# A change to a kernel

A Trainium2 kernel in Tile for eight cores. Each change is traced through the code before it is run; then its result is given, and at the end why.

## The inputs

From the reference program:

~~~python
kernel_name = 'mk_conv_seq_d1_conv_nchw512_aa349c'
_drawn_inputs = setup_float32
def setup_float32(seed: int = 0):
    np.random.seed(seed)
    _w = jnp.asarray
    def _rec_inputs():
        import jax
        import jax.numpy as jnp
        _gk = jax.random.key(0)
        x = -0.000125 + 0.9999 * jax.random.normal(jax.random.fold_in(_gk, 1), (4, 512, 128, 128), jnp.float32)
        return x
    x = _rec_inputs()
    def _L0_conv_setup():
        import jax, jax.numpy as jnp
        import numpy as np
        DIM = 512
        NB = 8
        BS = DIM // NB
        MODES = (64, 33)
        LAM = 0.01
        B, H, W = (4, 128, 128)
        def _complex_linear(zr, zi, wr, wi, br, bi):
            yr = jnp.einsum('bhwni,nij->bhwnj', zr, wr) - jnp.einsum('bhwni,nij->bhwnj', zi, wi) + br
            yi = jnp.einsum('bhwni,nij->bhwnj', zr, wi) + jnp.einsum('bhwni,nij->bhwnj', zi, wr) + bi
            return (yr, yi)
        def _softshrink(y, lam):
            return jnp.sign(y) * jnp.maximum(jnp.abs(y) - lam, 0.0)
        key = jax.random.key(0)
        ks = jax.random.split(key, 10)
        f32 = jnp.float32
        return {'x': jax.random.normal(ks[0], (B, DIM, H, W), dtype=f32), 'w1_real': jax.random.normal(ks[1], (NB, BS, BS), dtype=f32) * 0.02, 'w1_imag': jax.random.normal(ks[2], (NB, BS, BS), dtype=f32) * 0.02, 'b1_real': jax.random.normal(ks[3], (NB, BS), dtype=f32) * 0.02, 'b1_imag': jax.random.normal(ks[4], (NB, BS), dtype=f32) * 0.02, 'w2_real': jax.random.normal(ks[5], (NB, BS, BS), dtype=f32) * 0.02, 'w2_imag': jax.random.normal(ks[6], (NB, BS, BS), dtype=f32) * 0.02, 'b2_real': jax.random.normal(ks[7], (NB, BS), dtype=f32) * 0.02, 'b2_imag': jax.random.normal(ks[8], (NB, BS), dtype=f32) * 0.02, 'fuse_w': jax.random.normal(ks[9], (DIM, DIM), dtype=f32) * 0.02}
    _L0_conv_all = _L0_conv_setup()
    _L0_conv_in = {k: v for k, v in _L0_conv_all.items() if k in ('w1_real', 'w1_imag', 'b1_real', 'b1_imag', 'w2_real', 'w2_imag', 'b2_real', 'b2_imag', 'fuse_w', )}
    del _L0_conv_all
    return {
        "x": x,
        "L0_conv_w1_real": _L0_conv_in["w1_real"],
        "L0_conv_w1_imag": _L0_conv_in["w1_imag"],
        "L0_conv_b1_real": _L0_conv_in["b1_real"],
        "L0_conv_b1_imag": _L0_conv_in["b1_imag"],
        "L0_conv_w2_real": _L0_conv_in["w2_real"],
        "L0_conv_w2_imag": _L0_conv_in["w2_imag"],
        "L0_conv_b2_real": _L0_conv_in["b2_real"],
        "L0_conv_b2_imag": _L0_conv_in["b2_imag"],
        "L0_conv_fuse_w": _L0_conv_in["fuse_w"],
    }
def setup_float32(seed=0):
    import zlib
    import numpy as np
    out = dict(_drawn_inputs(seed))
    spreads = {}
    factors = {'L0_conv_w1_real': 8.0,
     'L0_conv_w1_imag': 8.0,
     'L0_conv_b1_real': 8.0,
     'L0_conv_b1_imag': 8.0,
     'L0_conv_w2_real': 8.0,
     'L0_conv_w2_imag': 8.0,
     'L0_conv_b2_real': 8.0,
     'L0_conv_b2_imag': 8.0}
    for name, (base, spread) in spreads.items():
        noise = np.random.default_rng([zlib.crc32(name.encode()), seed]).standard_normal(out[name].shape)
        drawn = base * np.exp(spread * noise) if base else spread * noise
        out[name] = jnp.asarray(drawn.astype(out[name].dtype))
    for name, factor in factors.items():
        out[name] = (out[name] * factor).astype(out[name].dtype)
    return out
def setup_inputs():
    return {k: jnp.asarray(v).astype(jnp.bfloat16) for k, v in setup_float32(0).items()}
~~~

## The kernel

This version passes the check below.

~~~python
from contextlib import ExitStack
import numpy as np
import ml_dtypes
from concourse import bass, mybir
from concourse.libnrt import PhysicalAddress, get_dma_mask_from_physical, logical_to_physical_core_id
ET = mybir.EngineType
ACT = mybir.ActivationFunctionType
ALU = mybir.AluOpType
BF = mybir.dt.bfloat16
F32 = mybir.dt.float32
GROUP = [list(range(8))]
LAM = 0.01
KW, KH = 33, 64
KWP = 5
def input_shard_spec():
    blk = (("core_a", "core_b", "hbm"), None, None)
    bias = (("core_a", "core_b", "hbm"), None)
    return {
        "L0_conv_w1_real": blk, "L0_conv_w1_imag": blk, "L0_conv_w2_real": blk, "L0_conv_w2_imag": blk,
        "L0_conv_b1_real": bias, "L0_conv_b1_imag": bias, "L0_conv_b2_real": bias, "L0_conv_b2_imag": bias,
    }
def _tables():
    n = np.arange(128)
    s = 1.0 / np.sqrt(128.0)
    th = 2 * np.pi * np.outer(n, np.arange(KH)) / 128
    tw = 2 * np.pi * np.outer(n, np.arange(KW)) / 128
    fh = np.concatenate([np.cos(th), -np.sin(th)], 1) * s
    fh2 = np.concatenate([np.concatenate([fh[p::2], fh[p::2]], 0) for p in (0, 1)], 1)
    fw = np.concatenate([np.cos(tw), np.sin(tw)], 1) * s
    ident = np.eye(128)
    c, i = np.cos(th).T * s, np.sin(th).T * s
    gri = np.concatenate([np.concatenate([c, -i], 0), np.concatenate([i, c], 0)], 1)
    gir = np.concatenate([np.concatenate([-i, c], 0), np.concatenate([c, i], 0)], 1)
    iw = np.zeros((128, 128))
    for kw in range(KW):
        a = (1.0 if kw == 0 else 2.0) * s
        iw[10 + 2 * kw] = a * np.cos(tw[:, kw])
        iw[11 + 2 * kw] = -a * np.sin(tw[:, kw])
    return np.concatenate([fh2, fw, ident, gri, gir, iw], 1).astype(ml_dtypes.bfloat16)
def _phys(arm, rank):
    return logical_to_physical_core_id(arm.logical - arm.logical % 8 + rank, arm.node_id_4)
def kernel(tc, ins, outs):
    nc = tc.nc
    out = outs[0]
    x = ins["x"]
    tab_d = nc.inline_tensor(_tables(), name="tab")
    zero_d = nc.inline_tensor(np.zeros((10, 8192), ml_dtypes.bfloat16), name="zero")
    with ExitStack() as es:
        pool = lambda name, bufs, **k: es.enter_context(tc.tile_pool(name=name, bufs=bufs, **k))
        const = pool("const", 1)
        p_t1 = pool("t1", 1)
        p_ck = pool("ck", 2)
        p_ex = pool("ex", 1)
        p_mine = pool("mine", 7)
        ps_a = pool("psa", 5, space=bass.MemoryType.PSUM)
        ps_o = pool("pso", 3, space=bass.MemoryType.PSUM)
        tab = const.tile([128, tab_d.shape[1]], BF, name="tabs")
        fh, cw, sw, ident = tab[:, 0:256], tab[:, 256:289], tab[:, 289:322], tab[:, 322:450]
        gri, gir, iw = tab[:, 450:706], tab[:, 706:962], tab[0:80, 962:1090]
        xa = const.tile([128, 32, 2, 128], BF, name="xa")
        xs_t = [const.tile([128, 4, 2048], BF, name=f"xs{i}") for i in range(2)]
        tok = const.tile([128, 32], BF, name="tok")
        ntok = [0]
        stage = const.tile([128, 2048], BF, name="stage")
        NS = 6
        slots_t = [const.tile([128, 7, 512], BF, name=f"slots{i}") for i in range(NS)]
        dr_t = [const.tile([128, 8, KWP * KH], BF, name=f"dr{i}") for i in range(2)]
        gd_t = [const.tile([80, 16, 512], BF, name=f"gd{i}") for i in range(2)]
        def load_xa(b, n, g0, g1, buf=xa):
            w = 32 // n
            for arm in tc.SwitchCoreId([ET.SP], n=128):
                for g in range(g0, g1):
                    for half in range(2):
                        c0 = 64 * (arm.logical % 8) + 32 * half + w * g
                        nc.sync.dma_start(
                            out=buf[64 * half:64 * half + 64, w * g:w * g + w, :, :].rearrange("p c r w -> p c (r w)"),
                            in_=x[b, c0:c0 + w, :, :].rearrange("c (p r) w -> p c (r w)", r=2))
        def load_xs(b):
            for arm in tc.SwitchCoreId([ET.SP], n=128):
                h0 = 16 * (arm.logical % 8)
                for ct in range(0, 4, 2):
                    nc.sync.dma_start(
                        out=xs_t[b % 2][:, ct:ct + 2, :],
                        in_=x[b, 128 * ct:128 * ct + 256, h0:h0 + 16, :].rearrange("(t c) h w -> c t (h w)", t=2))
        def mark():
            t = ntok[0]
            ntok[0] += 1
            nc.vector.memset(tok[:, t:t + 1], 0.0)
            return t
        def piece(kind, b, p):
            buf = xa if kind == "xa" else xs_t[b % 2]
            for arm in tc.SwitchCoreId([ET.Pool], n=128):
                rank = arm.logical % 8
                if rank == 0:
                    continue
                if kind == "xa":
                    for half in range(2):
                        c0 = rank * 64 + 32 * half + 8 * p
                        nc.gpsimd.dma_start(
                            out=buf[64 * half:64 * half + 64, 8 * p:8 * p + 8, :, :].rearrange("p c r w -> p c (r w)"),
                            in_=x[b, c0:c0 + 8, :, :].rearrange("c (p r) w -> p c (r w)", r=2))
                else:
                    nc.gpsimd.dma_start(
                        out=buf[:, p, :], in_=x[b, 128 * p:128 * p + 128, 16 * rank:16 * rank + 16, :].rearrange("c h w -> c (h w)"))
        feeds = []
        def feed_credit(kind, b, n=1):
            f = len(feeds)
            t = mark()
            feeds.append((kind, b, n))
            buf = xa if kind == "xa" else xs_t[b % 2]
            first = 1
            for arm in tc.SwitchCoreId([ET.Pool], n=128):
                if arm.logical % 8 == 0:
                    masks = [get_dma_mask_from_physical(int(arm) % 128, _phys(arm, k)) for k in range(first, first + 4)]
                    total = sum(bin(m).count("1") for m in masks)
                    for i, m in enumerate(masks):
                        pa = PhysicalAddress.from_phys(_phys(arm, first + i), node_id=arm.node_id_4)
                        cc.remote_sem_update(s_fcredit[f], pid=pa.pnc, routing_id=pa.rid, release=[tok[:, t:t + 1]] if i == 0 else [],
                                             dma_engine_mask=m, local_sem=l_fcredit)
                    cc.wait_inc(l_fcredit, total, block_collective=True)
                    total = sum(bin(get_dma_mask_from_physical(p, int(arm) % 128)).count("1") for p in [_phys(arm, k) for k in range(first, first + 4)])
                    cc.wait_inc(s_feed[f], n * total, acquire=[buf[:]])
                q = arm.logical % 8 - first
                if not 0 <= q < 4:
                    continue
                if kind == "xa":
                    for half in range(2):
                        c0 = 32 * half + 8 * q
                        nc.gpsimd.dma_start(
                            out=stage[64 * half:64 * half + 64, :].rearrange("p (c f) -> p c f", c=8),
                            in_=x[b, c0:c0 + 8, :, :].rearrange("c (p r) w -> p c (r w)", r=2))
                else:
                    nc.gpsimd.dma_start(out=stage[:], in_=x[b, 128 * q:128 * q + 128, 0:16, :].rearrange("c h w -> c (h w)"))
        def feed(part=0):
            f = len(feeds) - 1
            kind, b, n = feeds[f]
            buf = xa if kind == "xa" else xs_t[b % 2]
            first = 1
            for arm in tc.SwitchCoreId([ET.Pool], n=128):
                rank = arm.logical % 8
                here, root = int(arm) % 128, _phys(arm, 0)
                q = rank - first
                mine = 0 <= q < 4
                if mine:
                    mask = get_dma_mask_from_physical(here, root)
                    back = get_dma_mask_from_physical(root, here)
                    if part == 0:
                        cc.wait_inc(s_fcredit[f], bin(back).count("1"), block_collective=True)
                    pa = PhysicalAddress.from_phys(root, node_id=arm.node_id_4)
                    if kind == "xa":
                        cs = slice(8 // n * part, 8 // n * (part + 1))
                        src = stage[:].rearrange("p (c r w) -> p c r w", c=8, r=2)[:, cs, :, :]
                        dst = buf[:, 8 * q + cs.start:8 * q + cs.stop, :, :]
                    else:
                        cs = slice(2048 // n * part, 2048 // n * (part + 1))
                        src, dst = stage[:, cs], buf[:, q, cs]
                    cc.remote_dma(dst, src, remote_sem=s_feed[f], pid=pa.pnc, routing_id=pa.rid, dma_engine_mask=mask, local_sem=l_feed[f])
        def feed_settle():
            f = len(feeds) - 1
            first = 1
            for arm in tc.SwitchCoreId([ET.Pool], n=128):
                if 0 <= arm.logical % 8 - first < 4:
                    mask = get_dma_mask_from_physical(int(arm) % 128, _phys(arm, 0))
                    cc.wait_inc(l_feed[f], feeds[f][2] * bin(mask).count("1"), acquire_for_writing=[stage[:]], block_collective=True)
        flip = [0]
        def evict(o, i):
            flip[0] ^= 1
            if flip[0]:
                nc.scalar.copy(out=o, in_=i)
            else:
                nc.vector.tensor_copy(o, i)
        es.enter_context(tc.manual_schedule(engines={ET.PE, ET.Activation, ET.DVE, ET.SP, ET.Pool}))
        cc = es.enter_context(tc.collective(
            replica_groups=GROUP, shared_outs=[t[:] for t in slots_t + dr_t + gd_t + xs_t + [xa, tok]], sems=8 * NS + 34))
        left = list(cc.sems)
        take = lambda n: [left.pop(0) for _ in range(n)]
        s_data = [take(7) for _ in range(NS)]
        s_credit, s_x1, s_x2 = take(NS), take(4), take(8)
        l_data, l_x, s_feed, s_fcredit = take(6), take(2), take(4), take(4)
        l_credit, l_fcredit = take(1)[0], take(1)[0]
        l_feed = take(4)
        BL = nc.gpsimd.remote_dma_broadcast_local_sem_inc
        open_x, open_g = [], []
        def settle_g():
            while open_g:
                src = open_g.pop()
                if src is None:
                    continue
                for arm in tc.SwitchCoreId([ET.Pool], n=128):
                    if arm.logical % 8:
                        cc.wait_inc(l_x[1], BL * src[1], acquire_for_writing=[src[0][:]], block_collective=True)
        def settle_x():
            while open_x:
                sem, src = open_x.pop()
                cc.wait_inc(sem, BL, acquire_for_writing=[src], block_collective=True)
        warm = const.tile([128, 1], F32, name="warm")
        nc.vector.memset(warm[:], 0.0)
        nc.scalar.activation(warm[:], warm[:], ACT.Gelu)
        nc.sync.dma_start(out=tab[:, 0:256], in_=tab_d[:, 0:256])
        gs0 = p_ex.tile([128, KWP * 2, 512], BF, name="gs")
        early = gs0[:, 0:8, :].rearrange("p a (c r w) -> p (a c) r w", c=2, r=2)
        load_xa(0, 4, 0, 2, early)
        load_xa(0, 4, 2, 4)
        nc.sync.dma_start(out=tab[:, 256:1090], in_=tab_d[:, 256:1090])
        fwt = [stage[:, 1024 * t:1024 * t + 1024].rearrange("p (t c) -> p t c", t=2) for t in range(2)]
        for t in range(2):
            nc.sync.dma_start(out=fwt[t], in_=ins["L0_conv_fuse_w"][256 * t:256 * t + 256, :].rearrange("(t p) c -> p t c", p=128))
        w1 = const.tile([128, 128], BF, name="w1")
        w2 = const.tile([128, 128], BF, name="w2")
        bb = const.tile([128, 2], BF, name="bb")
        for col, r, i in ((0, "L0_conv_b1_real", "L0_conv_b1_imag"), (1, "L0_conv_b2_real", "L0_conv_b2_imag")):
            nc.gpsimd.dma_start(out=bb[0:64, col:col + 1], in_=ins[r][0, :].unsqueeze(1))
            nc.gpsimd.dma_start(out=bb[64:128, col:col + 1], in_=ins[i][0, :].unsqueeze(1))
        for q, w, r, i in ((nc.gpsimd, w1, "L0_conv_w1_real", "L0_conv_w1_imag"), (nc.sync, w2, "L0_conv_w2_real", "L0_conv_w2_imag")):
            q.dma_start(out=w[0:64, 0:64], in_=ins[r][0, :, :])
            q.dma_start(out=w[64:128, 64:128], in_=ins[r][0, :, :])
            q.dma_start(out=w[0:64, 64:128], in_=ins[i][0, :, :])
            q.dma_start(out=w[64:128, 0:64], in_=ins[i][0, :, :])
        load_xs(0)
        dd = const.tile([128, 8 * KWP, KH], BF, name="dd")
        nc.vector.memset(dd[:, 0:KWP, :], 0.0)
        nc.vector.memset(dd[:, KWP + KW:, :], 0.0)
        b1 = const.tile([128, 1], F32, name="b1")
        b2p = const.tile([128, 1], F32, name="b2p")
        b2m = const.tile([128, 1], F32, name="b2m")
        nid = const.tile([128, 128], BF, name="nid")
        wt = const.tile([128, 4, 512], BF, name="wt")
        wn = const.tile([128, 2, 4, 512], BF, name="wn")
        def prep_small():
            for w in (w1, w2):
                nc.vector.tensor_scalar(out=w[64:128, 0:64], in0=w[64:128, 0:64], scalar1=-1.0, scalar2=None, op0=ALU.mult)
            nc.vector.tensor_copy(b1[:], bb[:, 0:1])
            nc.vector.tensor_scalar(out=nid[:], in0=ident, scalar1=-1.0, scalar2=None, op0=ALU.mult)
            nc.vector.tensor_scalar(out=b2p[:], in0=bb[:, 1:2], scalar1=-1.0, scalar2=LAM, op0=ALU.mult, op1=ALU.add)
            nc.vector.tensor_scalar(out=b2m[:], in0=bb[:, 1:2], scalar1=-1.0, scalar2=-LAM, op0=ALU.mult, op1=ALU.add)
        def prep(ct):
            sl = slice(128 * ct, 128 * ct + 128)
            ps = ps_o.tile([128, 512], F32, name="po")
            for ot in range(4):
                o = slice(128 * ot, 128 * ot + 128)
                nc.tensor.matmul(ps[:, o], lhsT=fwt[ot // 2][:, ot % 2, sl], rhs=ident, start=True, stop=True)
            nc.vector.tensor_copy(wn[:, 0, ct, :], ps[:])
        def prep_plus():
            nc.scalar.copy(out=wt[:], in_=wn[:, 0, :, :])
            for ct in range(4):
                sl = slice(128 * ct, 128 * ct + 128)
                nc.vector.tensor_tensor(out=wt[:, ct, sl], in0=wt[:, ct, sl], in1=ident, op=ALU.add)
        def prep_swap():
            nc.sync.dma_start(out=wn[64:128, 1, :, :], in_=wn[0:64, 0, :, :])
            nc.sync.dma_start(out=wn[0:64, 1, :, :], in_=wn[64:128, 0, :, :])
        def s1(b):
            t1 = p_t1.tile([128, KH, 3, 64], BF, name="t1")
            def neg(q):
                if b == 0:
                    nc.scalar.mul(out=t1[:, :, 2, 8 * q:8 * q + 8], in_=t1[:, :, 0, 8 * q:8 * q + 8], mul=-1.0)
                else:
                    nc.vector.tensor_scalar(out=t1[:, :, 2, 8 * q:8 * q + 8], in0=t1[:, :, 0, 8 * q:8 * q + 8], scalar1=-1.0, scalar2=None, op0=ALU.mult)
                nc.vector.tensor_scalar(out=t1[:, :, 2, 32 + 8 * q:40 + 8 * q], in0=t1[:, :, 0, 32 + 8 * q:40 + 8 * q], scalar1=-1.0, scalar2=None, op0=ALU.mult)
            def step(g):
                pa = [ps_a.tile([128, 4, 2, KH], F32, name="ps") for _ in range(2)]
                for j in range(4):
                    for r in range(2):
                        for half in range(2):
                            p = slice(64 * half, 64 * half + 64)
                            nc.tensor.matmul(pa[half][:, j, :, :], lhsT=(early if b == 0 and g < 4 else xa)[p, 4 * g + j, r, :], rhs=fh[p, 128 * r:128 * r + 128], start=r == 0, stop=r == 1)
                for half in range(2):
                    c = slice(32 * half + 4 * g, 32 * half + 4 * g + 4)
                    evict(t1[:, :, 0:2, c].rearrange("w k r c -> w r k c"), pa[half][:].rearrange("w c r k -> w r k c"))
                if g % 2:
                    neg(g // 2)
            return t1, [lambda g=g: step(g) for g in range(8)]
        def s2_mlp(b, t1):
            zs, hs = {}, {}
            def s2(g):
                ps = ps_a.tile([128, 8, KW], F32, name="ps")
                z = p_ck.tile([128, 8, KW], BF, name="z", bufs=4)
                for j in range(8):
                    kh = 8 * g + j
                    nc.tensor.matmul(ps[:, j, :], lhsT=t1[:, kh, 0:2, :], rhs=cw, start=True, stop=False)
                    nc.tensor.matmul(ps[:, j, :], lhsT=t1[:, kh, 1:3, :], rhs=sw, start=False, stop=True)
                nc.scalar.copy(out=z[:], in_=ps[:])
                zs[g] = z
            def l1(g):
                ps = ps_a.tile([128, 8, KW], F32, name="ps")
                h = p_ck.tile([128, 8, KW], BF, name="h", bufs=2)
                nc.tensor.matmul(ps[:], lhsT=w1[:], rhs=zs[g][:], start=True, stop=True)
                nc.scalar.activation(h[:], ps[:], ACT.Gelu, bias=b1[:], scale=1.0)
                hs[g] = h
            late = []
            def finish():
                for g, d, t, z in late:
                    o = dd[:, KWP:KWP + KW, 8 * g:8 * g + 8].rearrange("c w h -> c h w")
                    nc.vector.tensor_tensor(out=t[:] if z else o, in0=d[:], in1=t[:], op=ALU.subtract)
                    if z:
                        nc.vector.tensor_tensor(out=o, in0=t[:], in1=z[:], op=ALU.subtract)
                late.clear()
            def l2(g):
                h, z = hs.pop(g), zs.pop(g)
                y = ps_a.tile([128, 8, KW], F32, name="ps")
                t = p_ck.tile([128, 8, KW], F32, name="t", bufs=3)
                nc.tensor.matmul(y[:], lhsT=w2[:], rhs=h[:], start=True, stop=True)
                d = y
                if b == 0:
                    d = ps_o.tile([128, 8, KW], F32, name="po")
                    nc.tensor.matmul(d[:], lhsT=w2[:], rhs=h[:], start=True, stop=False)
                    nc.tensor.matmul(d[:], lhsT=nid[:], rhs=z[:], start=False, stop=True)
                    z = None
                if b == 0 and g == 7:
                    finish()
                nc.vector.tensor_scalar(out=t[:], in0=y[:], scalar1=b2m[:], scalar2=b2p[:], op0=ALU.max, op1=ALU.min)
                if b == 0 and g < 7:
                    finish()
                late.append((g, d, t, z))
                if b or g == 7:
                    finish()
            def step(i):
                if i < 8:
                    s2(i)
                if 0 <= i - 1 < 8:
                    l1(i - 1)
                if 0 <= i - 2 < 8:
                    l2(i - 2)
            return [lambda i=i: step(i) for i in range(10)]
        def exchange1(b):
            dr = dr_t[b % 2]
            settle_x()
            inc = cc.remote_dma_broadcast_einops(
                dr[:], dd[:].rearrange("p (s k) h -> p s (k h)", s=8), remote_sem=s_x1[b], rearrange="R p S f -> S p R f", local_sem=l_x[0])
            open_x.append((l_x[0], dd[:]))
            cc.wait_inc(s_x1[b], inc, acquire=[dr[:]])
        def fuse(b, parts=1, sends=1):
            W = 512 // parts
            V = W // sends
            gs = []
            st = {}
            lo, hi = slice(0, 64), slice(64, 128)
            def move(o, px, py, c):
                nc.scalar.copy(out=o[lo, c], in_=px[lo, c])
                nc.vector.tensor_copy(o[hi, c], py[hi, c])
            def fstep(part, k):
                dr = dr_t[b % 2]
                if not gs:
                    gs.append(p_ex.tile([128, KWP * 2, 512], BF, name="gs"))
                two = k + 1 < KWP
                px, py = [ps_a.tile([128, W], F32, name="ps") for _ in range(2)]
                s0 = slice(k * KH, k * KH + KH)
                s1_ = slice((k + 1) * KH, (k + 2) * KH) if two else s0
                c0, c1 = (slice(0, W), slice(0, W)) if two else (slice(0, W // 2), slice(W // 2, W))
                for R in range(8):
                    f = dict(start=R == 0, stop=R == 7)
                    w = lambda p, t, c: wn[p, t, R // 2, W * part + c.start:W * part + c.stop]
                    nc.tensor.matmul(px[lo, c0], lhsT=dr[lo, R, s0], rhs=w(lo, R % 2, c0), **f)
                    nc.tensor.matmul(py[hi, c0], lhsT=dr[hi, R, s0], rhs=w(hi, 1 - R % 2, c0), **f)
                    nc.tensor.matmul(px[hi, c1], lhsT=dr[lo, R, s1_], rhs=w(lo, R % 2, c1), **f)
                    nc.tensor.matmul(py[lo, c1], lhsT=dr[hi, R, s1_], rhs=w(hi, 1 - R % 2, c1), **f)
                f0 = p_ck.tile([128, W], BF, name="f0")
                move(f0, px, py, c0)
                if two:
                    f1 = p_ck.tile([128, W], BF, name="f1")
                    move(f1, py, px, c1)
                    st[part, k], st[part, k + 1] = [(f0, gri, c0)], [(f1, gir, c1)]
                else:
                    move(f0, py, px, c1)
                    st[part, k] = [(f0, gri, c0), (f0, gir, c1)]
            def gstep(part, k):
                todo = st.pop((part, k))
                for ri in range(2):
                    ps = ps_a.tile([128, W], F32, name="ps")
                    for f, tb, c in todo:
                        nc.tensor.matmul(ps[:, c], lhsT=tb[:, 128 * ri:128 * ri + 128], rhs=f[:, c], start=True, stop=True)
                    evict(gs[0][:, 2 * k + ri, W * part:W * part + W], ps[:])
            def send(part, v):
                o = slice(W * part + V * v, W * part + V * v + V)
                gd = gd_t[b % 2]
                if part == 0 and v == 0:
                    settle_x()
                sem = s_x2.pop(0)
                for arm in tc.SwitchCoreId([ET.Pool], n=128):
                    if arm.logical % 8:
                        cc.remote_dma_broadcast_einops(
                            gd[:, :, o], gs[0][:, :, o], remote_sem=sem, rearrange="R (S a) j o -> S (R j) a o", local_sem=l_x[1])
                cc.wait_inc(sem, 14, acquire=[gd[:, :, o]])
                open_g.append((gs[0], parts * sends) if part == parts - 1 and v == sends - 1 else None)
            F = lambda p, k: (lambda: fstep(p, k))
            G = lambda p, *ks: (lambda: [gstep(p, k) for k in ks])
            return [f for p in range(parts) for f in
                    [F(p, 0), F(p, 2), G(p, 0, 1), F(p, 4), G(p, 2, 3), G(p, 4)] + [lambda p=p, v=v: send(p, v) for v in range(sends)]]
        def emit(b):
            st = {}
            def dense(i):
                ot, ch = i // 4, i % 4
                o = slice(128 * ot, 128 * ot + 128)
                ps = ps_o.tile([128, 512], F32, name="po")
                for ct in range(4):
                    nc.tensor.matmul(ps[:], lhsT=wt[:, ct, o], rhs=xs_t[b % 2][:, ct, 512 * ch:512 * ch + 512], start=ct == 0, stop=False)
                st[i] = ps
            def fin(i):
                ot, ch = i // 4, i % 4
                o = slice(128 * ot, 128 * ot + 128)
                gd = gd_t[b % 2]
                mine = p_mine.tile([128, 512], BF, name="mine")
                ps = st.pop(i)
                for r in range(4):
                    nc.tensor.matmul(ps[:, 128 * r:128 * r + 128], lhsT=gd[:, 4 * ch + r, o], rhs=iw, start=False, stop=r == 3)
                evict(mine[:], ps[:])
                gather(b, ot, ch, mine)
            def step(i):
                if i + 1 < 16 and i + 1 not in st:
                    dense(i + 1)
                fin(i)
            return [lambda: dense(0), lambda: dense(1)] + [lambda i=i: step(i) for i in range(16)]
        turn = [0]
        LAG = 4
        mines = []
        def gather(b, ot, ch, mine):
            n = turn[0]
            turn[0] += 1
            mines.append(mine)
            slots, data, credit = slots_t[n % NS], s_data[n % NS], s_credit[n % NS]
            for arm in tc.SwitchCoreId([ET.Pool, ET.SP], n=128):
                rank = arm.logical % 8
                here, root = int(arm) % 128, _phys(arm, 0)
                if rank == 0:
                    masks = [get_dma_mask_from_physical(here, _phys(arm, k)) for k in range(1, 8)]
                    if n >= NS:
                        if n > NS:
                            cc.wait_inc(l_credit, sum(bin(m).count("1") for m in masks), block_collective=True)
                        for k in range(1, 8):
                            pa = PhysicalAddress.from_phys(_phys(arm, k), node_id=arm.node_id_4)
                            cc.remote_sem_update(credit, pid=pa.pnc, routing_id=pa.rid, release=[slots[:]] if k == 1 else [],
                                                 dma_engine_mask=masks[k - 1], local_sem=l_credit)
                        if n == 63:
                            cc.wait_inc(l_credit, sum(bin(m).count("1") for m in masks), block_collective=True)
                    for k in range(1, 8):
                        got = bin(get_dma_mask_from_physical(_phys(arm, k), here)).count("1")
                        cc.wait_inc(data[k - 1], got, acquire=[slots[:, k - 1, :]])
                    rows = out[b, 128 * ot:128 * ot + 128, :, :].rearrange("c (k q h) w -> c k q (h w)", k=8, q=4)
                    nc.sync.dma_start(out=rows[:, 0, ch, :], in_=mine[:])
                    for k in range(1, 8, 2):
                        nc.sync.dma_start(out=rows[:, k:min(k + 2, 8), ch, :], in_=slots[:, k - 1:min(k + 1, 7), :])
                else:
                    mask = get_dma_mask_from_physical(here, root)
                    if n >= NS:
                        back = get_dma_mask_from_physical(root, here)
                        cc.wait_inc(credit, bin(back).count("1"), block_collective=True)
                    if n >= LAG:
                        cc.wait_inc(l_data[(n - LAG) % 6], bin(mask).count("1"), acquire_for_writing=[mines[n - LAG][:]], block_collective=True)
                    pa = PhysicalAddress.from_phys(root, node_id=arm.node_id_4)
                    cc.remote_dma(slots[:, rank - 1, :], mine[:], remote_sem=data[rank - 1], pid=pa.pnc, routing_id=pa.rid, dma_engine_mask=mask,
                                  local_sem=l_data[n % 6])
                    if n == 63:
                        for m in range(n - LAG + 1, n + 1):
                            cc.wait_inc(l_data[m % 6], bin(mask).count("1"), acquire_for_writing=[mines[m][:]], block_collective=True)
        run = lambda fs: [f() for f in fs]
        def merge(*lists):
            at = sorted((((i + 0.5) / len(l), n, i) for n, l in enumerate(lists) for i in range(len(l))))
            return [lists[n][i] for _, n, i in at]
        def pieces(kind, b):
            return [lambda p=p: piece(kind, b, p) for p in range(4)]
        t1, st = s1(0)
        run(st)
        prep_small()
        for ct in range(3):
            prep(ct)
        mid = s2_mlp(0, t1)
        run(mid[0:1])
        prep(3)
        prep_swap()
        load_xa(1, 2, 0, 1)
        run(mid[1:])
        exchange1(0)
        prep_plus()
        nc.vector.memset(xa[:, 16:32, 0, 0:1], 0.0)
        load_xa(1, 2, 1, 2)
        for g in gd_t:
            nc.sync.dma_start(out=g[0:10, :, :], in_=zero_d[:, :].rearrange("p (a o) -> p a o", a=16))
        for arm in tc.SwitchCoreId([ET.SP], n=128):
            if arm.logical % 8 == 0:
                for ct in range(0, 4, 2):
                    nc.sync.dma_start(
                        out=xs_t[1][:, ct:ct + 2, :],
                        in_=x[1, 128 * ct:128 * ct + 256, 0:16, :].rearrange("(t c) h w -> c t (h w)", t=2))
        e = emit(0)
        t1, st = s1(1)
        run(st[0:2])
        e[0]()
        fg = fuse(0, 2)
        run(fg[0:7])
        run(fg[7:9])
        e[1]()
        e = e[2:]
        run(e[0:1])
        run(fg[9:11])
        run(e[1:2])
        run(fg[11:])
        run(st[2:5])
        run(e[2:3])
        run(st[5:6])
        run(e[3:4])
        run(st[6:8])
        feed_credit("xa", 2, 4)
        mid = s2_mlp(1, t1)
        ld = pieces("xa", 2)
        run(merge(e[4:7], mid[0:5], ld[0:2]))
        feed(0)
        run(merge(e[7:9], mid[5:8], ld[2:3]))
        feed(1)
        run(merge(e[9:10], mid[8:], ld[3:4]))
        for b in range(4):
            if b == 3:
                run(e[2:])
                break
            if b > 0:
                mid = s2_mlp(b + 1, t1)
                feed_settle()
                feed_credit("xs", b + 1, 4)
                ld = pieces("xs", b + 1)
                run(merge(e[2:4], mid[0:3], ld[0:1]))
                for p in range(4):
                    feed(p)
                    run([e[4 + p]] + mid[3 + 2 * p:5 + 2 * p] + ld[1 + p:2 + p])
            settle_g()
            exchange1(b + 1)
            m = 10 if b == 0 else 8
            if b == 0:
                run(e[10:11])
                feed(2)
                run(e[11:12])
                feed(3)
                run(merge(e[12:14], pieces("xs", 1)))
            elif b == 1:
                run(e[8:9])
                feed_settle()
                feed_credit("xa", 3, 4)
                ld = pieces("xa", 3)
                run(e[9:10] + ld[0:1])
                for p in range(2):
                    feed(p)
                    run(e[10 + p:11 + p] + ld[p + 1:p + 2])
                fg = fuse(2, 1, 2)
                run(fg[0:2])
                feed(2)
                run(e[12:13] + ld[3:4])
                run(fg[2:4])
                feed(3)
                run(e[13:14])
            else:
                run(e[8:14])
            if b != 1:
                fg = fuse(b + 1, 1, 2)
                run(fg[0:4])
            run(fg[4:7])
            run(e[14:15])
            run(fg[7:8])
            e1 = emit(b + 1)
            e1[0]()
            run(e[15:])
            e = e1[2:]
            if b < 2:
                t1, st = s1(b + 2)
                run(st[0:4])
                run(e[0:1])
                run(st[4:6])
                run(e[1:2])
                run(st[6:8])
            else:
                run(e[0:2])
        feed_settle()
        settle_g()
        settle_x()
~~~

## The check

Each version is built for the chip and then run in the instruction-level simulator with its race detector on. The run must end, and the outputs must be finite and agree with the reference within bounds. A version can fail by a data race, a semaphore race, a deadlock, NaN or inf, wrong values, a read of memory that it has not written, or a refusal by the build. The simulator fills memory that was never written with NaN and refuses most reads of bytes that still belong to an earlier tile. Tile gives a tile its slot at its first write; tiles of one tag take their slots in the order in which the code first writes them, while other ready work may be reordered; a deadlock over slots is found when the kernel is built. The race detector takes semaphore waits and drains, with what follows from them, as order. Queue order serves between TensorE's matmuls and transposes, except in the row-tile case below; on another engine it does not order a compute instruction's write after an earlier compute instruction's read, whatever the distance. It also counts as data races, when nothing orders them, two engines on one PSUM bank and 32-partition quadrant, reads included; two matmuls from different row tiles of one tiling mode into one bank and quadrant; and two Pool instructions in which different Q7 cores both read or both write the same 16 partitions, the cores being counted from each operand's start partition. A wait on an engine's compute instruction covers its earlier compute instructions. Most reads of SBUF or PSUM bytes last written under another tensor's name are refused, padding included.

## Change 1, to the kernel above

~~~diff
--- before.py
+++ after.py
@@ -119,7 +119,7 @@
                                              dma_engine_mask=m, local_sem=l_fcredit)
                     cc.wait_inc(l_fcredit, total, block_collective=True)
                     total = sum(bin(get_dma_mask_from_physical(p, int(arm) % 128)).count("1") for p in [_phys(arm, k) for k in range(first, first + 4)])
-                    cc.wait_inc(s_feed[f], n * total, acquire=[buf[:]])
+                    cc.wait_inc(s_feed, n * total, acquire=[buf[:]])
                 q = arm.logical % 8 - first
                 if not 0 <= q < 4:
                     continue
@@ -154,14 +154,14 @@
                     else:
                         cs = slice(2048 // n * part, 2048 // n * (part + 1))
                         src, dst = stage[:, cs], buf[:, q, cs]
-                    cc.remote_dma(dst, src, remote_sem=s_feed[f], pid=pa.pnc, routing_id=pa.rid, dma_engine_mask=mask, local_sem=l_feed[f])
+                    cc.remote_dma(dst, src, remote_sem=s_feed, pid=pa.pnc, routing_id=pa.rid, dma_engine_mask=mask, local_sem=l_feed)
         def feed_settle():
             f = len(feeds) - 1
             first = 1
             for arm in tc.SwitchCoreId([ET.Pool], n=128):
                 if 0 <= arm.logical % 8 - first < 4:
                     mask = get_dma_mask_from_physical(int(arm) % 128, _phys(arm, 0))
-                    cc.wait_inc(l_feed[f], feeds[f][2] * bin(mask).count("1"), acquire_for_writing=[stage[:]], block_collective=True)
+                    cc.wait_inc(l_feed, feeds[f][2] * bin(mask).count("1"), acquire_for_writing=[stage[:]], block_collective=True)
         flip = [0]
         def evict(o, i):
             flip[0] ^= 1
@@ -171,14 +171,13 @@
                 nc.vector.tensor_copy(o, i)
         es.enter_context(tc.manual_schedule(engines={ET.PE, ET.Activation, ET.DVE, ET.SP, ET.Pool}))
         cc = es.enter_context(tc.collective(
-            replica_groups=GROUP, shared_outs=[t[:] for t in slots_t + dr_t + gd_t + xs_t + [xa, tok]], sems=8 * NS + 34))
+            replica_groups=GROUP, shared_outs=[t[:] for t in slots_t + dr_t + gd_t + xs_t + [xa, tok]], sems=5 * NS + 28))
         left = list(cc.sems)
         take = lambda n: [left.pop(0) for _ in range(n)]
-        s_data = [take(7) for _ in range(NS)]
+        s_data = [take(4) for _ in range(NS)]
         s_credit, s_x1, s_x2 = take(NS), take(4), take(8)
-        l_data, l_x, s_feed, s_fcredit = take(6), take(2), take(4), take(4)
-        l_credit, l_fcredit = take(1)[0], take(1)[0]
-        l_feed = take(4)
+        l_data, l_x, s_fcredit = take(6), take(2), take(4)
+        l_credit, l_fcredit, l_feed, s_feed = take(4)
         BL = nc.gpsimd.remote_dma_broadcast_local_sem_inc
         open_x, open_g = [], []
         def settle_g():
@@ -431,9 +430,9 @@
                                                  dma_engine_mask=masks[k - 1], local_sem=l_credit)
                         if n == 63:
                             cc.wait_inc(l_credit, sum(bin(m).count("1") for m in masks), block_collective=True)
-                    for k in range(1, 8):
-                        got = bin(get_dma_mask_from_physical(_phys(arm, k), here)).count("1")
-                        cc.wait_inc(data[k - 1], got, acquire=[slots[:, k - 1, :]])
+                    for k in range(1, 8, 2):
+                        got = sum(bin(get_dma_mask_from_physical(_phys(arm, j), here)).count("1") for j in range(k, min(k + 2, 8)))
+                        cc.wait_inc(data[k // 2], got, acquire=[slots[:, k - 1:min(k + 1, 7), :]])
                     rows = out[b, 128 * ot:128 * ot + 128, :, :].rearrange("c (k q h) w -> c k q (h w)", k=8, q=4)
                     nc.sync.dma_start(out=rows[:, 0, ch, :], in_=mine[:])
                     for k in range(1, 8, 2):
@@ -446,7 +445,7 @@
                     if n >= LAG:
                         cc.wait_inc(l_data[(n - LAG) % 6], bin(mask).count("1"), acquire_for_writing=[mines[n - LAG][:]], block_collective=True)
                     pa = PhysicalAddress.from_phys(root, node_id=arm.node_id_4)
-                    cc.remote_dma(slots[:, rank - 1, :], mine[:], remote_sem=data[rank - 1], pid=pa.pnc, routing_id=pa.rid, dma_engine_mask=mask,
+                    cc.remote_dma(slots[:, rank - 1, :], mine[:], remote_sem=data[(rank - 1) // 2], pid=pa.pnc, routing_id=pa.rid, dma_engine_mask=mask,
                                   local_sem=l_data[n % 6])
                     if n == 63:
                         for m in range(n - LAG + 1, n + 1):
~~~

### Trace

1. Hunks in the diff's order.
- `feed_credit`: rank 0's wait on `s_feed[f]` becomes a wait on one `s_feed` for all feeds; `acquire=[buf[:]]` stays.
- `feed`: `remote_dma` increments the one `s_feed` at the root and one `l_feed` at the sender.
- `feed_settle`: waits on the one `l_feed`.
- Semaphores: `sems=5 * NS + 28`; `s_data` has 4 per slot in place of 7; `s_feed` and `l_feed` are single.
- `gather` at the root: waits over pairs of ranks on `data[k // 2]`, acquiring `slots[:, k - 1:min(k + 1, 7), :]`.
- `gather` at senders: `remote_sem=data[(rank - 1) // 2]`.
No tile, shape, bank or pool tag changes.

2. Semaphore count. `5 * NS + 28` is 58 with NS = 6. The takes are 24 for `s_data`, 6 + 4 + 8 = 18, then 6 + 2 + 4 = 12, then 4, which sum to 58. The old sum was 42 + 18 + 16 + 2 + 4 = 82 = 48 + 34. `l_credit, l_fcredit, l_feed, s_feed = take(4)` unpacks four single semaphores, so no use needs an index.

3. Pair mapping. Ranks 1 and 2 give index 0, 3 and 4 give 1, 5 and 6 give 2, and 7 gives 3. The root's k = 1, 3, 5, 7 gives 0, 1, 2, 3. `got` adds the mask counts of j = k and k + 1, and of 7 alone for k = 7. The acquired ranges are slots 0:2, 2:4, 4:6 and 6:7, exactly what each of the SP queue's DMAs reads.

4. Can turn n + 6 of one rank fill the pair's count for turn n? Turn 0 uses slot 0 with no credit. Turn 6 of rank 1 waits on `credit`, which the root sends with `release=[slots[:]]` on k == 1, the first update in its collective order. That release covers the reads of all seven parts of turn 0, and those reads follow all four pair waits. Rank 2's turn-0 increments are therefore consumed before rank 1's turn-6 send. A middle turn such as 30 and the last, 63, repeat this with their own slot's credit. The pair sharing is closed by the `release=[slots[:]]` line.

5. `l_feed`. Each sender runs `feed_settle`, with `block_collective=True`, before the next `feed_credit`: f0 is settled at b = 1's start, f1 after `e[8:9]`, f2 at b = 2's start, and f3 at the end. Each settle expects 4 parts of that sender's own mask count. No later feed of the same sender can add to it first, so merging these four is ordered by the settle.

6. `s_feed`. The feeds are f0 = ("xa", 2), f1 = ("xs", 2), f2 = ("xa", 3), f3 = ("xs", 3), each n = 4, with ranks 1 to 4 sending. Each wait expects 4 parts from four senders. The question is whether a send of f+1 can land while the wait of f still lacks a part of another rank.

7. Does the root's own collective stream close this by stopping at `cc.wait_inc(s_feed, ..., acquire=[buf[:]])`? The call has no `block_collective=True`, unlike its neighbours. Suppose it did stop there. At b = 1 a sender runs `feed(0)`, then `e[4]`, whose gather waits on `credit` (turn 20, beyond NS), and only later `feed(1)` to `feed(3)`. The root would send that credit only in its own gather, after a feed wait that needs part 3. That would be a cycle in the version that passes. So the printed code supports a wait that holds the readers of `buf`, not the stream that sends later credits.

8. f0 to f1. The wait of f0 guards `xa`, read by `s1(2)` on TensorE at the end of b = 0. Those steps' evictions run partly on VectorE. `feed_credit("xs", 2)` then does `mark()`, a VectorE memset, and releases `tok[:, t:t + 1]`. A wait on that memset covers earlier VectorE work, including evictions of matmuls that read `xa` after the f0 wait. The f1 credit thus follows f0's completion.

9. f1 to f2. The wait of f1 guards `xs_t[0]`. Its first reader is `dense` of `emit(2)`, reached at `e1[0]()` at the end of b = 1. But `feed_credit("xa", 3, 4)` comes right after `run(e[8:9])`, with `feed(0)` to `feed(3)` of f2 before `e1[0]()`. The token of f2 follows VectorE work that never depends on `xs_t[0]`, so step 8's argument is missing here.

10. Does another path order rank 4's last part of f1 before rank 1's first part of f2? `feed_settle` in rank 1 covers only rank 1's own sends. `s_fcredit[2]` comes from the root after its token. The root's gather credits before that point release slots filled six turns earlier: turn `e[8]` depends on slot data of `e[2]`, which precedes `feed(0)` of f1. `exchange1(2)` waits on dr data only at its readers, and `fuse(2)` comes after the f2 credit. Nothing printed makes the root see rank 4's f1 part before it sends credit f2.

11. Consequence. Rank 1's f2 increments to `s_feed` can arrive while rank 4's f1 part is in flight. The f1 wait's threshold can then be met by f2 increments from rank 1, with `xs_t[0][:, 3, ...]` not landed. The Trainium skill's DMA engines page describes this for transfers sharing one semaphore: a later transfer's early completions can fill an earlier wait's count. Before the change, `s_feed[1]` and `s_feed[2]` kept these apart.

12. f2 to f3. The f2 wait guards `xa`, read by `s1(3)` at the end of b = 1's pass, before `feed_credit("xs", 3)` and its `mark()` at b = 2. The order of step 8 returns, so only the f1/f2 overlap is open.

13. Weighing. Counts, indices, the paired slots and the merged `l_feed` hold. The single `s_feed` has two feeds outstanding at once at b = 1, and a wait of f1 can be met by increments of f2. A detector looking at order rather than timing should report that whatever the schedule. The stale read of `xs_t[0]` is its possible follow-on, less direct. The forecast is a semaphore race; the remaining doubt is the unprinted semantics of `wait_inc`.

Verdict before the run: it fails with a semaphore race (chance of passing: 10 in 100).

### Result

The version failed with a semaphore race.

~~~text
concourse.bass_interp.WorkerRaceCondition: Worker process crashed during simulation: 1 (exit code 1)
Worker 1 raised bass_rust.SemaphoreRace: core 4 (I-22046) increments semaphore 158:collective_57_88 from 448 to 456 and is ordered neither after PE (I-188664)'s wait for it >= 448 nor after core 4 (I-16871) (incremented it to 232), core 4 (I-17790) (incremented it to 240), core 4 (I-18646) (incremented it to 248), core 1 (I-16873) (incremented it to 264), core 1 (I-17791) (incremented it to 280), core 3 (I-16877) (incremented it to 296), core 2 (I-16875) (incremented it to 312), core 3 (I-17793) (incremented it to 328), core 2 (I-17792) (incremented it to 344), core 1 (I-18647) (incremented it [cut]
~~~

## Trying a fix

Steps 9 to 11 found it. Parts are 8 from core 4 and 16 each from cores 1 to 3, so four parts total 224. PE's 448 is f1's wait; core 4's 448 to 456 is f2's first part. The list is cut. Adjacent feeds need separate semaphores.

~~~diff
--- before.py
+++ after.py
@@ -120,5 +120,5 @@
                     cc.wait_inc(l_fcredit, total, block_collective=True)
                     total = sum(bin(get_dma_mask_from_physical(p, int(arm) % 128)).count("1") for p in [_phys(arm, k) for k in range(first, first + 4)])
-                    cc.wait_inc(s_feed, n * total, acquire=[buf[:]])
+                    cc.wait_inc(s_feed[f % 2], n * total, acquire=[buf[:]])
                 q = arm.logical % 8 - first
                 if not 0 <= q < 4:
@@ -155,5 +155,5 @@
                         cs = slice(2048 // n * part, 2048 // n * (part + 1))
                         src, dst = stage[:, cs], buf[:, q, cs]
-                    cc.remote_dma(dst, src, remote_sem=s_feed, pid=pa.pnc, routing_id=pa.rid, dma_engine_mask=mask, local_sem=l_feed)
+                    cc.remote_dma(dst, src, remote_sem=s_feed[f % 2], pid=pa.pnc, routing_id=pa.rid, dma_engine_mask=mask, local_sem=l_feed)
         def feed_settle():
             f = len(feeds) - 1
@@ -172,5 +172,5 @@
         es.enter_context(tc.manual_schedule(engines={ET.PE, ET.Activation, ET.DVE, ET.SP, ET.Pool}))
         cc = es.enter_context(tc.collective(
-            replica_groups=GROUP, shared_outs=[t[:] for t in slots_t + dr_t + gd_t + xs_t + [xa, tok]], sems=5 * NS + 28))
+            replica_groups=GROUP, shared_outs=[t[:] for t in slots_t + dr_t + gd_t + xs_t + [xa, tok]], sems=5 * NS + 29))
         left = list(cc.sems)
         take = lambda n: [left.pop(0) for _ in range(n)]
@@ -178,5 +178,6 @@
         s_credit, s_x1, s_x2 = take(NS), take(4), take(8)
         l_data, l_x, s_fcredit = take(6), take(2), take(4)
-        l_credit, l_fcredit, l_feed, s_feed = take(4)
+        l_credit, l_fcredit, l_feed = take(3)
+        s_feed = take(2)
         BL = nc.gpsimd.remote_dma_broadcast_local_sem_inc
         open_x, open_g = [], []
~~~

Now f0 and f2 share one semaphore, f1 and f3 the other. PE waits for f0 in `s1(2)` before f2's token, and for f1 in `dense` of `emit(2)` before f3's token; VectorE evictions carry both orders to the credits. The takes sum to 24 + 18 + 12 + 3 + 2 = 59, matching `5 * NS + 29`. The remaining risk is a fault in the paired slots or the single `l_feed` that the first race hid, which looks small. Chance of passing: 90 in 100.

The patched version passed the check.

The pass confirms that separating neighbouring feeds closes the reported race and that no second fault was hidden behind it; the paired slots and the single `l_feed` passed with it, though no run tested either alone. The patched version was not run on a chip. The patch cures the fault and adds no order or wait. It gives up one merged semaphore, 59 in place of 58. The sentence "Adjacent feeds need separate semaphores" was too broad: by steps 8 and 12, f0 with f1 and f2 with f3 are ordered, and only f1 and f2 had to be kept apart.

## Why change 1 failed

A plain `cc.wait_inc` only declares the count: later accesses of its `acquire=` buffers wait, and the root's next credit does not. An increment that the wait did not count must be ordered after the wait or after the increments it counted; the detector applies this whichever lands first. Before the change, `s_feed[f]` gave each feed its own semaphore.

On a chip no stale read is shown: PE has already run `fuse(2)` matmuls needing every core's `exchange1(2)`, issued after its `feed(3)`, which makes an early fill unlikely but does not rule it out.

The trace in hindsight. The forecast was right. Steps 9 and 10 decided it. Step 7's open point is settled: the wait holds later accesses of `buf`, not the stream that sends later credits, and here PE executes it.
Step 9 is imprecise in "never depends on `xs_t[0]`": `dense` of `emit(0)` reads `xs_t[0]`, and `evict` puts some of those results through VectorE; what is missing is dependence on a reader of the second feed's data.
Step 11's early fill is not what the run shows: the reported increment comes after the full count, and the step leaves out PE's earlier `fuse(2)` waits. Steps 2 to 5 hold, and the patched version keeps the paired slots and the single `l_feed`. Steps 8 and 12 hold too. The same kind of order, from PE's wait through a VectorE eviction to a later token, lets feeds two apart share a semaphore in the patched version.

To carry over. When per-transfer remote semaphores are merged into one, check for each wait that every later increment of that semaphore is ordered after the wait, on the engine that executes it, or after the increments that the wait counted. A credit sent after that wait gives the first order. A plain `cc.wait_inc` alone does not: it only declares the count, and this core's later reads and writes of its `acquire=` buffers wait for it.
